# A change to a kernel

A Trainium2 kernel in raw Bass. Each change is traced through the code before it is run; then its result is given, and at the end why.

## The inputs

From the reference program:

~~~python
kernel_name = 'mk_perceiver_d2_seqx_r8_9d4441'
~~~

The reference program's inputs, by name, type and shape:

~~~text
x: float32 [128, 32, 128]
ctx_1024: float32 [128, 257, 128]
L0_xattn_Wk: float32 [128, 128]
L0_xattn_Wv: float32 [128, 128]
L0_xattn_bv: float32 [128]
L0_xattn_Wq: float32 [128, 128]
L0_xattn_bq: float32 [128]
L0_xattn_Wo: float32 [128, 128]
L0_xattn_bo: float32 [128]
L0_attn_Wq: float32 [128, 128]
L0_attn_bq: float32 [128]
L0_attn_Wk: float32 [128, 128]
L0_attn_bk: float32 [128]
L0_attn_Wv: float32 [128, 128]
L0_attn_bv: float32 [128]
L0_attn_Wpos: float32 [128, 128]
L0_attn_Wf: float32 [128, 128]
L0_attn_bf: float32 [128]
L0_attn_u: float32 [16, 8]
L0_attn_v: float32 [16, 8]
L0_attn_gamma: float32 [128]
L0_attn_beta: float32 [128]
L0_ffn_Wg: float32 [128, 8]
L0_ffn_alpha: float32 [8]
L0_ffn_ln_w: float32 [8, 128]
L0_ffn_ln_b: float32 [8, 128]
L0_ffn_fc1_w: float32 [8, 128, 512]
L0_ffn_fc1_b: float32 [8, 512]
L0_ffn_fc2_w: float32 [8, 512, 128]
L0_ffn_fc2_b: float32 [8, 128]
L1_xattn_Wq: float32 [128, 128]
L1_xattn_Wk: float32 [128, 128]
L1_xattn_Wv: float32 [128, 128]
L1_xattn_Wo: float32 [128, 128]
L1_xattn_bo: float32 [128]
L1_attn_w_q: float32 [128, 128]
L1_attn_w_k: float32 [128, 32]
L1_attn_w_v: float32 [128, 32]
L1_attn_w_o: float32 [128, 128]
L1_attn_norm_w: float32 [128]
L1_ffn_router_w: float32 [8, 128]
L1_ffn_w1: float32 [8, 128, 512]
L1_ffn_w2: float32 [8, 512, 128]
~~~

## The kernel

This version passes the check below. Parts that the changes do not touch are left out, as marked.

~~~python
from contextlib import ExitStack
import numpy as np
import concourse.bass as bass
from concourse import mybir
from concourse.alu_op_type import AluOpType as ALU
F32 = mybir.dt.float32
I32 = mybir.dt.int32
U32 = mybir.dt.uint32
ACT = mybir.ActivationFunctionType
AX = mybir.AxisListType
DS = bass.ds
P = 128
D = 128
SEQS, LEN = 128, 32
CTX = 257
B4 = P // LEN
TILES = SEQS // B4
HALF = TILES // 2
H, HD = 16, 8
G, H4 = 4, 4
KC = 86
CHUNKS = ((0, 86), (86, 86), (172, 85))
# ... lines 23 to 85 left out
class Tile:
    def __init__(self, step, p, stage, halves=HALF, unroll=2):
        self.half, self.par, self.unroll = step + (p - stage) // unroll, (p - stage) % unroll, unroll
        self.two = self.par % 2
        self.known = isinstance(step, int)
        self.live = not self.known or 0 <= self.half < halves
# ... lines 92 to 94 left out
    def cols(self, width=P):
        return DS(self.n * width, width) if not self.known else slice(self.n * width, (self.n + 1) * width)
    def nth(self, each=1):
        return (self.n + 1) * each
    def nth_of_pair(self, each=1):
        return (self.half + 1) * each
    def past(self, back=1):
        return not self.known or self.n >= back
# ... lines 103 to 106 left out
    def before(self, back=1, each=1):
        return (self.n + 1 - back) * each
def over_tiles(eng, stages, work, halves=HALF, unroll=2):
    if unroll > 2:
        halves = halves * 2 // unroll
    lag = -(-stages // unroll)
    first = lag + 1
    for step in range(first):
        for p in range(unroll):
            work(lambda s, a=step, b=p: Tile(a, b, s, halves, unroll))
    with eng.Fori(first, halves) as step:
        for p in range(unroll):
            work(lambda s, a=step, b=p: Tile(a, b, s, halves, unroll))
    for step in range(halves, halves + lag):
        for p in range(unroll):
            work(lambda s, a=step, b=p: Tile(a, b, s, halves, unroll))
def each_step(count, work):
    for n in range(count):
        work(n, lambda stage: Tile(n // 2, n % 2, stage))
class Tail:
    def __init__(self, m, name, forms, scratch=None):
        self.m, self.forms = m, forms
        self.bnst, self.mv, self.rstd = scratch or (m.bnst, m.mv, m.rstd)
        self.x_new = m.sem(name + "_x_new")
        self.stats_done = m.sem(name + "_stats_done")
        self.mv_ready = m.sem(name + "_mv_ready")
        self.kept = m.sem(name + "_mv_kept")
        self.pool_step = m.sem(name + "_norm_step")
        self.steps = 1 + 3 * len(forms)
        self.group_steps = 3 + 3 * len(forms)
    def dve(self, dve, t):
# ... lines 138 to 140 left out
        nc.vector.bn_stats(self.bnst[:, t.par, :], m.X[:, t.cols()]).then_inc(self.stats_done, 1)
# ... lines 142 to 172 left out
    def keep(self, dve, t):
# ... lines 174 to 176 left out
        nc.vector.bn_stats(self.bnst[:, t.par, :], m.X[:, t.cols()]).then_inc(self.stats_done, 1)
# ... lines 178 to 197 left out
    def pool(self, pool, t):
# ... lines 199 to 204 left out
        for out, a, b in self.forms:
            r = self.rstd[:, 0:1]
            for n, (dst, x, y, op) in enumerate(((r, mv[:, 1:2], a, ALU.mult), (r, r, b, ALU.add),
                                                 (out[:, t.cols(1)], r, C_POW, ALU.pow))):
# ... lines 209 to 211 left out
        nc.gpsimd.tensor_tensor(m.MEAN[:, t.cols(1)], mv[:, 0:1], m.const[:, C_ONES:C_ONES + 1],
                                ALU.mult).then_inc(self.pool_step, 1)
def normed(m, out, t, factor):
    return m.nc.vector.tensor_scalar(out, m.X[:, t.cols()], m.MEAN[:, t.cols(1)], factor[:, t.cols(1)],
                                     ALU.subtract, ALU.mult)
class Chip:
# ... lines 218 to 223 stand in the diff
    x_in = [m.sem("x_in_a"), m.sem("x_in_b")]
# ... lines 225 to 231 stand in the diff
    ones_row = c[0:1, C_ONES:C_ONES + P]
    ws = m.w
    with nc.Block() as block:
        @block.sync
        def _(sp):
            for n in range(2):
                sp.dma_start(m.X[:, n * 2048:(n + 1) * 2048].rearrange("p (t d) -> p t d", d=D),
# ... lines 239 to 247 stand in the diff
            mm = nc.tensor.matmul
            one = dict(start=True, stop=True)
            mm(m.ps[0][:, 0:D], ws["Wq0"][:, :], ws["Wk0"][:, :], **one)
            mm(m.ps[0][:, D:D + 1], ws["Wk0"][:, :], m.cols[:, m.c_bq0:m.c_bq0 + 1], **one)
            mm(m.ps[1][:, 0:D], ws["Wv0"][:, :], ws["Wo0T"][:, :], **one).then_inc(folded, 1)
            bias = [("bv0", "Wo0T", 0), ("bv_a", "Wf", 1), (None, None, 2)]
            for n, (vec, wt, row) in enumerate(bias):
                dst = m.ps[2 + n][:, 0:D]
                if vec:
                    k = m.colidx[vec]
                    mm(dst, m.cols[:, k:k + 1].broadcast_to([D, P]), ws[wt][:, :], start=True, stop=False)
                mm(dst, ones_row, m.rows[0:1, row * D:(row + 1) * D], start=not vec, stop=True).then_inc(folded, 1)
# ... lines 260 to 263 left out
        def _(dve):
# ... lines 265 to 267 left out
            nc.vector.tensor_copy(m.last_values[:, :], m.ps[6][:, 0:D]).then_inc(last_done, 1)
# ... lines 269 to 274 left out
            for n, dst in enumerate((m.b0, m.bA, m.bX)):
# ... lines 276 to 279 left out
                c[:, C_M16:C_M16 + H].rearrange("p (g h) -> p h g", g=G).unsqueeze(3).broadcast_to(
                    [P, H4, G, LEN]), ALU.mult).then_inc(evac, 1)
            for k, (a, b) in enumerate(((m.colidx["bq_a"], m.colidx["u"]), (m.colidx["bq_a"], m.colidx["v"]))):
                nc.vector.tensor_tensor(m.bqu[:, k:k + 1], m.cols[:, a:a + 1], m.cols[:, b:b + 1],
                                        ALU.add).then_inc(evac, 1)
# ... lines 285 to 298 stand in the diff
    ps = m.ps
# ... lines 300 to 314 stand in the diff
            elif a.past():
                pe.wait_ge(s[read_a], a.before())
            if b.live and b.past():
# ... lines 318 to 343 stand in the diff
                if t.live:
                    pe.wait_ge(s["probs"], t.nth())
                    if t.past():
                        pe.wait_ge(s["pT"], t.before())
                    for c, (k0, rows) in enumerate(CHUNKS):
                        last = nc.tensor.transpose(ps[5][:rows, c * P:(c + 1) * P], prob[:, t.par, k0:k0 + rows], ident)
                    last.then_inc(s["pT_ps"], 1)
                t = at(6)
                if t.live:
                    pe.wait_ge(s["oT"], t.nth())
                    if t.past():
                        pe.wait_ge(tail.x_new, t.before())
                    nc.tensor.matmul(ps[7][:, 0:D], oT[:, t.par, :], m.N0[:, :], start=True, stop=True).then_inc(s["y_ps"], 1)
                t, t2 = at(1), at(9)
                if t.live or t2.live:
                    bank_read(pe, t, t2, "q", "q2")
# ... lines 360 to 362 left out
                if t2.live:
                    pe.wait_ge(s["z2T"], t2.nth())
                    nc.tensor.matmul(ps[2][:, P:2 * P], m.w["Wq_a"][:, :], z2T[:, t2.par, :],
                                     start=True, stop=True).then_inc(s["q2_ps"], 1)
                t = at(5)
                if t.live:
# ... lines 369 to 374 stand in the diff
                    bank_read(pe, t, t2, "zT", "z2T")
                if t.live:
                    pe.wait_ge(s["z"], t.nth())
                    nc.tensor.transpose(ps[0][:, 0:P], z[:, t.par, :], ident).then_inc(s["zT_ps"], 1)
                if t2.live:
                    pe.wait_ge(s["z2"], t2.nth())
                    nc.tensor.transpose(ps[0][:, P:2 * P], z2[:, t2.par, :], ident).then_inc(s["z2T_ps"], 1)
# ... lines 382 to 401 stand in the diff
                if t.live:
                    act.wait_ge(s["q_ps"], t.nth())
                    if t.past(2):
                        act.wait_ge(s["scores"], t.before(2))
                    nc.scalar.activation(qT[:, t.par, :], ps[2][:, 0:P], ACT.Identity, scale=s0,
                                         bias=m.c0[:, 0:1]).then_inc(s["q"], 1)
                if t2.live:
                    nc.scalar.activation(m.QV[:, t2.cols()], ps[2][:, P:2 * P], ACT.Identity,
                                         bias=m.bqu[:, 1:2]).then_inc(s["q2"], 1)
                t = at(2)
                if t.live:
                    act.wait_ge(s["maxed"], t.nth())
                    if t.past(2):
                        act.wait_ge(s["pT_ps"], t.before(2))
                        act.wait_ge(s["recip"], t.before(2))
                    nc.scalar.activation(prob[:, t.par, :], ps[3 + t.par][:, 0:CTX], ACT.Exp,
# ... lines 418 to 420 left out
                if t2.live:
                    act.wait_ge(s["z2T_ps"], t2.nth())
                if t.live:
# ... lines 424 to 426 left out
                    nc.scalar.activation(zT[:, t.par, :], ps[0][:, 0:P], ACT.Copy).then_inc(s["zT"], 1)
                if t2.live:
                    if t2.past(2):
                        act.wait_ge(s["q2_ps"], t2.before(2))
                    nc.scalar.activation(z2T[:, t2.par, :], ps[0][:, P:2 * P], ACT.Identity,
                                         scale=m.cols[:, gamma:gamma + 1],
                                         bias=m.cols[:, beta:beta + 1]).then_inc(s["z2T"], 1)
                t = at(5)
                if t.live:
# ... lines 436 to 438 left out
                    nc.scalar.activation(oT[:, t.par, :], ps[1][:, 0:P], ACT.Copy).then_inc(s["oT"], 1)
                t = at(4)
                if t.live:
                    act.wait_ge(s["o_ps"], t.nth())
                    act.wait_ge(s["recip"], t.nth())
                    if t.past(2):
# ... lines 445 to 454 stand in the diff
                        dve.wait_ge(s["zT_ps"], t.before(2))
                    normed(m, z[:, t.par, :], t, m.RZ).then_inc(s["z"], 1)
                t = at(2)
                if t.live:
                    dve.wait_ge(s["scores"], t.nth())
                    if t.past(2):
                        dve.wait_ge(s["probs"], t.before(2))
                    nc.vector.tensor_reduce(nmax[:, t.par:t.par + 1], ps[3 + t.par][:, 0:CTX], AX.X, ALU.max,
                                            negate=True).then_inc(s["maxed"], 1)
                t = at(3)
                if t.live:
                    dve.wait_ge(s["pT_ps"], t.nth())
                    if t.past(2):
                        dve.wait_ge(s["o_ps"], t.before(2))
                    nc.vector.tensor_copy(pT[:85, t.par, 2, :], ps[5][:85, 2 * P:3 * P])
                    nc.vector.tensor_copy(pT[:KC, t.par, 0:2, :], ps[5][:KC, 0:2 * P]).then_inc(s["pT"], 1)
                    if t.past(2):
                        dve.wait_ge(s["o"], t.before(2))
                    nc.vector.reciprocal(recip[:, t.par:t.par + 1], total[:, t.par:t.par + 1]).then_inc(s["recip"], 1)
                t = at(6)
                if t.live:
                    dve.wait_ge(s["y_ps"], t.nth())
                    dve.wait_ge(s["xb"], t.nth())
                    nc.vector.tensor_tensor(m.X[:, t.cols()], ps[7][:, 0:D], xb[:, t.par, :],
                                            ALU.add).then_inc(tail.x_new, 1)
                    tail.dve(dve, t)
                t = at(7)
                if t.live:
                    dve.wait_ge(tail.pool_step, t.nth(tail.steps))
# ... lines 484 to 493 stand in the diff
                        pool.wait_ge(tail.x_new, t.before(2))
                    nc.gpsimd.tensor_tensor(xb[:, t.par, :], m.X[:, t.cols()], m.b0[:, :], ALU.add).then_inc(s["xb"], 1)
# ... lines 496 to 508 stand in the diff
    moved_a = m.sem("p3_moved_a")
    with ExitStack() as own, nc.Block() as block:
        rows = own.enter_context(nc.sbuf_tensor("p3_rows", [P, 4, H * LEN], F32))
        @block.tensor
        def _(pe):
            for i in range(LEN):
# ... lines 515 to 517 left out
                last = nc.tensor.matmul(bank[:, :, 0:i + 1], m.QV[:, i::LEN], m.ptab[:, :, LEN - i:LEN + 1],
                                        start=True, stop=(i == LEN - 1))
                if i < LEN - 1:
                    last = nc.tensor.matmul(bank[:, :, i + 1:LEN], m.QV[:, i + 1::LEN], m.ptab[:, :, 0:LEN - 1 - i],
                                            start=False, stop=True)
                last.then_inc(done, 1)
        @block.vector
        def _(dve):
            for i in range(0, LEN, 2):
# ... lines 527 to 529 left out
                nc.vector.tensor_copy(rows[:, i % 4, :], ps[i % 8][:, :]).then_inc(moved, 1)
        @block.scalar
        def _(act):
            for i in range(1, LEN, 2):
# ... lines 534 to 536 left out
                nc.scalar.activation(rows[:, i % 4, :], ps[i % 8][:, :], ACT.Copy).then_inc(moved_a, 1)
        @block.sync
        def _(sp):
            for i in range(LEN):
                sp.wait_ge(moved_a if i % 2 else moved, i // 2 + 1)
                sp.dma_start(m.bd_dram[:, :, i, :], rows[:, i % 4, :].rearrange(
# ... lines 543 to 545 left out
class Routing:
    GROUP = 4
    READY = 8
    AFTER = 16
    TOP = 12
    def __init__(self, m, name, layer, sb, own, tail, turned_ps, logit_ps, rank_ps, o_ps, zT_ps):
# ... lines 552 to 555 left out
        self.o_done, self.zT_done = o_ps, zT_ps
        self.s = {n: m.sem(name + "_" + n) for n in (
            "loaded", "z", "zT_ps", "zT", "logit_ps", "logits", "rev", "top", "sum", "carry", "rank_ps", "ranked", "prod",
            "slotf", "slot", "dest", "pad", "x", "count_ps", "step", "exp", "mapped", "gaps", "pads")}
        self.scattered = m.sem(name + "_scattered")
        part = lambda n, shape, dt=F32: own.enter_context(nc.sbuf_tensor(name + "_" + n, shape, dt))
# ... lines 562 to 578 left out
        self.full, self.before = part("full", [P, E, TILES]), part("before", [P, E, E])
# ... lines 580 to 595 left out
    def sp_gaps(self, sp):
        m, s = self.m, self.s
        sp.wait_ge(s["gaps"], 1)
        for e in range(E):
            n = sp.value_load(self.count_i[0:1, e:e + 1], min_val=0, max_val=TOKENS)
            sp.dma_start(m.xs_dram[DS(n + e * REGION, P), :], self.pad[:, e, :]).then_inc(s["mapped"], 16)
# ... lines 602 to 627 left out
    def pe_turn(self, pe, n):
        m, s = self.m, self.s
        g, j = self.group_at(n, 2, 2)
        if g is not None:
# ... lines 632 to 634 left out
            for i in range(2):
                t = 2 * pair + i
                pe.wait_ge(s["z"], t + 1)
                last = m.nc.tensor.transpose(self.turned_ps[:, i * P:(i + 1) * P], self.z[:, t % self.GROUP, :],
                                             m.const[:, C_ID:C_ID + P])
            last.then_inc(s["zT_ps"], 1)
    def pe_logits(self, pe, n):
        m, s = self.m, self.s
        g, j = self.group_at(n, 3, 2)
        if g is not None:
# ... lines 645 to 650 left out
            for i in range(2):
                col = (2 * j + i) * E
                last = m.nc.tensor.matmul(self.logit_ps[:, col:col + E], self.zT[:, pair % 2, i * P:(i + 1) * P],
                                          self.wg[:, :], start=True, stop=True)
            last.then_inc(s["logit_ps"], 1)
# ... lines 656 to 683 left out
    def act_tags(self, act):
        m = self.m
        for k in range(TOPK):
            where = m.const[:, C_DEST:C_DEST + TOPK * TILES].rearrange("p (t k) -> p t k", k=TOPK)[:, :, k]
            m.nc.scalar.activation(self.x[:, :, k, D], where, ACT.Copy).then_inc(self.s["dest"], 1)
    def act_turned(self, act, n, newest):
        s = self.s
        g, j = self.group_at(n, 2, 2)
        if g is not None:
# ... lines 693 to 698 left out
            self.m.nc.scalar.activation(self.zT[:, pair % 2, :], self.turned_ps, ACT.Copy).then_inc(s["zT"], 1)
# ... lines 700 to 709 left out
    def act_slots(self, act, n):
        s = self.s
        g, j = self.group_at(n, 7)
        if g is not None:
            w = TOPK * self.GROUP
            act.wait_ge(s["slotf"], g + 1)
            self.m.nc.scalar.activation(self.slot[:, g * w:(g + 1) * w], self.slotf[:, g % 2, :], ACT.Copy).then_inc(s["slot"], 1)
# ... lines 717 to 763 left out
        l, r, eq, at = self.logits[:, :, :], self.rest[:, :, :], self.same[:, :, :], self.spot[:, :]
# ... lines 765 to 786 left out
        r, eq, at = self.rest[:, :, :], self.same[:, :, :], self.spot[:, :]
# ... lines 788 to 837 left out
        count_i, full, before, job = self.count_i, self.full, self.before, self.job
# ... lines 839 to 895 left out
def self_attention(m, name, relative):
    nc, ps, c = m.nc, m.ps, m.const
# ... lines 898 to 903 left out
    ident = c[:, C_ID:C_ID + P]
    col = lambda n: m.cols[:, m.colidx[n]:m.colidx[n] + 1]
    scale = float(D if relative else HD) ** -0.5
    STEPS = TILES + Routing.AFTER
    quad = m.quad[:, :].rearrange("p (g n) -> p g n", g=G)
    zT_ps, oT_ps = ps[4][:, 0:P], ps[4][:, P:2 * P]
    q_ps, k_ps, q2_ps = ps[5][:, 0:P], ps[5][:, P:2 * P], ps[5][:, 2 * P:3 * P]
    v_ps, o_ps = ps[6], ps[7]
    y_ps = quad[:, 0, P:2 * P]
    FOLDS = range(16, 16 + E)
    with ExitStack() as own, nc.Block() as block:
        sb = lambda n, shape: own.enter_context(nc.sbuf_tensor(name + "_" + n, shape, F32))
# ... lines 916 to 921 left out
        mx, recip = sb("mx", [P, 2, H]), sb("recip", [P, 2, H])
        o, oT, xb, zres = (sb(n, [P, 2, P]) for n in ("o", "oT", "xb", "zres"))
# ... lines 924 to 937 left out
        def _(sp):
            by_rows = m.bd_dram.rearrange("s h i n -> s (h i) n")
            def work(n, at):
                t = at(2)
                if t.live:
                    if t.past(2):
                        sp.wait_ge(s["summed"], t.before(2))
                    sp.dma_start(bd[:, t.par, :].rearrange("p (b n) -> p b n", b=B4),
                                 by_rows[t.cols(B4)].rearrange("b p n -> p b n")).then_inc(bd_in[t.par], 16)
                    if 1 <= t.n <= E:
                        load_expert(m, sp, 0, t.n - 1, s["experts_in"])
                    if t.n == 1:
                        for dst, src in ((m.ln_w, "ln_wT"), (m.ln_b, "ln_bT"), (m.b1, "b1_T")):
                            sp.dma_start(dst[:, :], m.a[src]).then_inc(s["experts_in"], 16)
                    if t.n == E + 1:
                        sp.dma_start(m.bias[:, :].rearrange("p (e f) -> p e f", e=E)[:, :, 0:D],
                                     m.a["b2"].rearrange("p (e d) -> p e d", e=E)).then_inc(s["experts_in"], 16)
# ... lines 955 to 960 left out
        def _(pe):
            mm = nc.tensor.matmul
            def work(n, at):
                t = at(3)
                if t.live:
# ... lines 966 to 971 left out
                    for b in range(B4):
                        for g in range(G):
                            rows, keys = slice(32 * g, 32 * g + 32), slice(b * LEN, (b + 1) * LEN)
                            last = mm(quad[:, g, keys], q_all[rows, t.par, b], kT[rows, t.par, keys],
# ... lines 976 to 993 left out
                if t.live:
                    if t.past():
                        pe.wait_ge(s["v"], t.before(1, H4))
                    for b in range(B4):
                        last = mm(v_ps[:, b * D:(b + 1) * D], zT4[:, t.par, b], wv, start=True, stop=True)
# ... lines 999 to 1017 left out
                if relative and n in FOLDS:
                    e = FOLDS.index(n)
                    pe.wait_ge(s["experts_in"], 16 * (2 * E + 4))
                    for k in range(e * FC, (e + 1) * FC):
                        last = mm(bias_ps[:, k:k + 1], m.w1[:, k * P:(k + 1) * P], m.ln_b[:, e:e + 1],
# ... lines 1023 to 1026 left out
                if t.live:
                    pe.wait_ge(s["pT"], t.nth())
                    pe.wait_ge(s["v"], t.nth(H4))
                    for b in range(B4):
                        for g in range(G):
                            w, n = H4 * (HD + 1), b * G + g
                            last = mm(o_ps[b * LEN:(b + 1) * LEN, g * w:(g + 1) * w],
# ... lines 1034 to 1039 left out
        def _(act):
            def work(n, at):
# ... lines 1042 to 1075 left out
                if t.live:
# ... lines 1077 to 1080 left out
                    for h in range(H4):
                        rows = slice(h * LEN, (h + 1) * LEN)
# ... lines 1083 to 1095 left out
        def _(dve):
# ... lines 1097 to 1108 left out
            def work(n, at):
# ... lines 1110 to 1184 left out
        def _(pool):
            def work(n, at):
                routing.pool_tail(pool, n)
                routing.pool_scatter(pool, n, 0)
                t = at(3)
                if t.live:
                    pool.wait_ge(s["maxed"], t.nth())
                    sc = by_head(score[:, t.par, :])
                    nc.gpsimd.tensor_tensor(sc, sc, mx[:, t.par, :].unsqueeze(2).broadcast_to([P, H, LEN]),
                                            ALU.subtract).then_inc(s["shifted"], 1)
                t = at(4)
                if t.live:
                    if t.past(2):
                        pool.wait_ge(tail.x_new, t.before(2))
                    if relative:
                        more = m.bA[:, :]
                    else:
                        pool.wait_ge(s["zres"], t.nth())
                        more = zres[:, t.par, :]
                    nc.gpsimd.tensor_tensor(xb[:, t.par, :], m.X[:, t.cols()], more, ALU.add).then_inc(s["xb"], 1)
                routing.pool_scatter(pool, n, 1)
# ... lines 1206 to 1208 left out
def relative_attention(m):
    self_attention(m, "p4", True)
def causal_attention(m):
    self_attention(m, "p8", False)
def cross_many_heads(m):
    nc, ps, c = m.nc, m.ps, m.const
    LAST = 2 * P
# ... lines 1216 to 1219 left out
    ctx_in = [m.sem("p6_ctx_in_a"), m.sem("p6_ctx_in_b")]
# ... lines 1221 to 1224 left out
    ident = c[:, C_ID:C_ID + P]
# ... lines 1226 to 1232 left out
    with ExitStack() as own, nc.Block() as block:
        sb = lambda n, shape: own.enter_context(nc.sbuf_tensor("p6_" + n, shape, F32))
        ctxT = sb("ctxT", [P, 2, B4, CTX])
        z, zT, oT, xb = (sb(n, [P, 2, P]) for n in ("z", "zT", "oT", "xb"))
# ... lines 1237 to 1243 left out
        halves, recip = sb("halves", [P, 2, LEN]), sb("recip", [P, LEN])
# ... lines 1245 to 1248 left out
        last_values = m.vl_dram.rearrange("(t b) (g e) -> g t b e", b=B4, g=G)
        def seq(t, b, back=0):
            return t.unit(b, back, B4)
        def past(t, b, back):
            return t.past_unit(b, back, B4)
        @block.sync
        def _(sp):
            def work(at):
                t = at(0)
                if t.live:
                    if t.past(2):
                        sp.wait_ge(joined.x_new, t.before(2))
                    sp.dma_start(y[:, t.par, :], results[t.cols(), :]).then_inc(y_in[t.par], 16)
                t = at(2)
                if t.live:
                    if t.past(2):
                        sp.wait_ge(s["kv_ps"], t.before(2, B4))
                    sp.dma_start(ctxT[:, t.par], m.ctxT_dram[:, t.cols(B4 * CTX)].rearrange(
                        "d (b k) -> d b k", k=CTX)).then_inc(ctx_in[t.par], 16)
                    if t.past(2):
                        sp.wait_ge(s["sums_ps"], t.before(2, B4))
                    for g in range(G):
                        sp.dma_start(vl[32 * g:32 * g + 1, t.par, :, g, :], last_values[g:g + 1, DS(t.n, 1)].rearrange(
                            "g a b e -> g (a b) e")).then_inc(vl_in[t.par], 16)
                    if t.known and 1 <= t.n <= E:
                        load_expert(m, sp, 1, t.n - 1, experts_in)
# ... lines 1275 to 1278 left out
        def _(pe):
            mm = nc.tensor.matmul
            def scores_turned(t, b, following):
# ... lines 1282 to 1289 left out
                for n in range(2):
                    for g in range(G):
                        rows = slice(32 * g, 32 * g + 32)
                        mm(out[g][:, n * P:(n + 1) * P], kT[rows, b, n * P:(n + 1) * P], q_all[rows, t.par, b],
                           start=True, stop=False, tile_position=(32 * g, 0))
                    for g in range(G):
                        two = slice(32 * g, 32 * g + 2)
                        last = mm(out[g][:, n * P:(n + 1) * P], second[two, :], nmT[two, b % 2, :],
# ... lines 1298 to 1306 left out
            def weigh(t, b):
# ... lines 1308 to 1325 left out
                for g in range(G):
                    last = mm(out[g], ones[:, 0:32], pS[:, b % 2, g, :],
# ... lines 1328 to 1336 left out
            def scores(t, b):
# ... lines 1338 to 1344 left out
                for g in range(G):
                    rows = slice(32 * g, 32 * g + 32)
                    last = mm(scores_in(b)[g // 2][:, g % 2, 0:CTX], q_all[rows, t.par, b], kT[rows, b, :],
                              start=True, stop=True, tile_position=(32 * g, 0))
                last.then_inc(s["scores"], 1)
            def keys_and_values(t, b):
# ... lines 1351 to 1354 left out
                for n in range(2):
                    last = mm(ps[6][:, LAST + n * P:LAST + (n + 1) * P], ctxT[:, t.par, b, n * P:(n + 1) * P],
# ... lines 1357 to 1364 left out
            def steps(at):
                cur, nxt, prev = at(3), at(2), at(4)
                for b in range(B4):
# ... lines 1368 to 1390 left out
                    if b == 2 and prev.live:
                        pe.wait_ge(s["oT"], seq(prev, B4 - 1))
                        bank_read(cur, prev, b)
                        mm(misc_ps, oT[:, prev.par, :], m.w["WoT_x"][:, :], start=True, stop=True).then_inc(s["y_ps"], 1)
            over_tiles(pe, 4, steps)
        @block.scalar
        def _(act):
            first_rows = c[:, C_FIRST_ROWS:C_FIRST_ROWS + 1]
            def steps(at):
                cur, nxt = at(3), at(2)
                for b in range(B4):
# ... lines 1402 to 1410 left out
                    if t.live:
# ... lines 1412 to 1415 left out
                        nc.scalar.activation(nmT[:, u % 2, :], max_ps, ACT.Copy).then_inc(s["mT"], 1)
# ... lines 1417 to 1422 left out
                    if t.live:
# ... lines 1424 to 1427 left out
                        nc.scalar.activation(kv[:, u, :].rearrange("p (k n) -> p k n", k=2)[:, :, 0:LAST], kv_ps,
                                             ACT.Copy).then_inc(s["kv"], 1)
            over_tiles(act, 4, steps)
        @block.vector
        def _(dve):
# ... lines 1433 to 1440 left out
            def finish(t, b):
                dve.wait_ge(s["masked"], seq(t, b))
                if past(t, b, 1):
                    dve.wait_ge(s["oT"], seq(t, b, 1))
# ... lines 1445 to 1447 left out
                nc.vector.reciprocal(recip[:, :], halves[:, 1, :]).then_inc(s["recip"], 1)
                dve.wait_ge(s["recip"], seq(t, b))
                if b == 0 and t.past(2):
                    dve.wait_ge(s["y_ps"], t.before(2))
                nc.vector.tensor_tensor(oT[:, t.par, b * LEN:(b + 1) * LEN], halves[:, 0, :], recip[:, :],
                                        ALU.mult).then_inc(s["oT"], 1)
            def largest(t, b):
                dve.wait_ge(s["scores"], seq(t, b))
                if past(t, b, 2):
                    dve.wait_ge(s["mT_ps"], seq(t, b, 2))
                for bank, cols, most, near in zip(scores_in(b), (0, 2 * LEN), ("most_a", "most_b"), ("near_a", "near_b")):
                    top, end = (nm[:, b % 2, cols + k:cols + 2 * LEN:LEN] for k in (1, 0))
                    nc.vector.tensor_reduce(top, bank[:, :, 0:CTX], AX.X, ALU.max, negate=True).then_inc(s[most], 1)
                    dve.wait_ge(s[most], seq(t, b))
                    nc.vector.tensor_tensor(end, bank[:, :, LAST], top, ALU.add).then_inc(s[near], 1)
            def steps(at):
                cur, nxt, prev = at(3), at(2), at(4)
                for b in range(B4):
# ... lines 1466 to 1490 left out
                    if b == 2 and prev.live:
                        dve.wait_ge(s["y_ps"], prev.nth())
                        dve.wait_ge(s["xb"], prev.nth())
# ... lines 1494 to 1506 left out
        def _(pool):
            def steps(at):
                cur, nxt, prev = at(3), at(2), at(4)
                for b in range(B4):
                    t, u = (cur, b + 3) if b + 3 < B4 else (nxt, b + 3 - B4)
                    if t.live:
                        if past(t, u, 4):
                            pool.wait_ge(s["scores"], seq(t, u, 4))
# ... lines 1515 to 1525 left out
                    if b == 0 and t.live:
                        pool.wait_ge(y_in[t.par], t.nth_of_pair(16))
# ... lines 1528 to 1535 left out
                    if b == 1 and prev.live:
                        if prev.past(2):
                            pool.wait_ge(tail.x_new, prev.before(2))
                        nc.gpsimd.tensor_tensor(xb[:, prev.par, :], m.X[:, prev.cols()], m.bX[:, :], ALU.add).then_inc(s["xb"], 1)
# ... lines 1540 to 1557 left out
def experts(m, name, layer):
    nc, ps = m.nc, m.ps
    s = {n: m.sem(name + "_" + n) for n in ("xT_ps", "xT", "w", "h_ps", "h", "aT", "y_ps", "y", "dest", "go")}
    SETS = 8
    FIRST, SECOND, STAGES = 1, 4, 6
    HALVES = JOBS // 2
    x_in = [m.sem(name + f"_x_in{n}") for n in range(SETS)]
    scattered = [m.sem(name + f"_scattered{n}") for n in range(SETS)]
    gelu = ACT.Gelu_apprx_tanh if layer == 0 else ACT.Gelu
    ident = m.const[:, C_ID:C_ID + P]
    biased = layer == 0
    with ExitStack() as own, nc.Block() as block:
        sb = lambda n, shape: own.enter_context(nc.sbuf_tensor(name + "_" + n, shape, F32))
# ... lines 1571 to 1582 left out
        def _(sp):
            def work(at):
                t = at(0)
                if t.live:
                    if t.past(SETS):
                        sp.wait_ge(s["xT_ps"], t.before(SETS))
                        sp.wait_ge(s["dest"], t.before(SETS))
                    row = sp.value_load(m.job_row[0:1, t.cols(1)], min_val=0, max_val=SPARE + (E - 1) * P)
                    sp.dma_start(x[:, t.par, :], m.xs_dram[DS(row, P), :]).then_inc(x_in[t.par], 16)
            over_tiles(sp, STAGES, work, HALVES, SETS)
        @block.gpsimd
        def _(pool):
            def work(at):
                t = at(6)
                if t.live:
                    pool.wait_ge(s["y"], t.nth())
                    pool.wait_ge(s["dest"], t.nth())
                    if t.past():
                        pool.wait_ge(s["go"], t.before())
                    nc.gpsimd.tensor_tensor(tiny[:, :], m.const[:, 0:1], m.const[:, 0:1], ALU.mult).then_inc(s["go"], 1)
                    nc.gpsimd.indirect_dma_start(
                        m.ys_dram[:, :], bass.IndirectOffsetOnAxis(ap=dest[:, t.par:t.par + 1], axis=0),
                        y[:, t.par, :], None).then_inc(scattered[t.par], 16)
            over_tiles(pool, STAGES, work, HALVES, SETS)
            for sem in scattered:
                pool.wait_ge(sem, 16 * JOBS // SETS)
        @block.tensor
        def _(pe):
            held = []
            def work(at):
                p = at(0).par
                if p == 0:
                    held[:] = experts_of(mybir.EngineType.PE, at(0).half, SECOND)
                t = at(SECOND)
                if t.live:
                    pe.wait_ge(s["aT"], t.nth())
                    if t.past(2):
                        pe.wait_ge(s["y"], t.before(2))
                    for f in range(FC):
                        last = nc.tensor.matmul(ps[6 + t.two][:, 0:D], aT[:, t.two, f * P:(f + 1) * P],
                                                m.w2[:, DS(held[p] + f * D, D)], start=(f == 0), stop=(f == FC - 1))
                    last.then_inc(s["y_ps"], 1)
                t = at(1)
                if t.live:
                    pe.wait_ge(x_in[t.par], t.nth_of_pair(16))
                    if t.past(2):
                        pe.wait_ge(s["xT"], t.before(2))
                    nc.tensor.transpose(ps[t.two][:, 0:P], x[:, t.par, 0:D], ident).then_inc(s["xT_ps"], 1)
                t = at(2)
                if t.live:
                    pe.wait_ge(s["xT"], t.nth())
                    pe.wait_ge(s["w"], t.nth())
                    if t.past(2):
                        pe.wait_ge(s["h" if biased else "aT"], t.before(2))
                    for f in range(FC):
                        last = nc.tensor.matmul(ps[2 + t.two][:, f * P:(f + 1) * P], w[:, t.two, f * P:(f + 1) * P],
                                                xT[:, t.two, :], start=True, stop=True)
                    last.then_inc(s["h_ps"], 1)
            over_tiles(pe, STAGES, work, HALVES, SETS)
        @block.scalar
        def _(act):
            def work(at):
                t = at(3)
                if t.live:
                    act.wait_ge(s["h" if biased else "h_ps"], t.nth())
                    if t.past(2):
                        act.wait_ge(s["y_ps"], t.before(2))
                    nc.scalar.activation(aT[:, t.two, :], h[:, t.two, :] if biased else ps[2 + t.two][:, :],
                                         gelu).then_inc(s["aT"], 1)
                t = at(1)
                if t.live:
                    act.wait_ge(s["xT_ps"], t.nth())
                    if t.past(2):
                        act.wait_ge(s["h_ps"], t.before(2))
                    nc.scalar.activation(xT[:, t.two, :], ps[t.two][:, 0:P], ACT.Copy).then_inc(s["xT"], 1)
                    act.wait_ge(x_in[t.par], t.nth_of_pair(16))
                    if t.past(SETS):
                        act.wait_ge(scattered[t.par], t.half * 16)
                    nc.scalar.activation(dest[:, t.par:t.par + 1], x[:, t.par, D:D + 1], ACT.Copy).then_inc(s["dest"], 1)
            over_tiles(act, STAGES, work, HALVES, SETS)
        @block.vector
        def _(dve):
            held = []
            def work(at):
                p = at(0).par
                if p == 0:
                    held[:] = experts_of(mybir.EngineType.DVE, at(0).half, FIRST)
                t = at(SECOND)
                if t.live:
                    dve.wait_ge(s["y_ps"], t.nth())
                    if t.past(SETS):
                        dve.wait_ge(scattered[t.par], t.half * 16)
                    if biased:
                        nc.vector.tensor_tensor(y[:, t.par, :], ps[6 + t.two][:, 0:D], m.bias[:, DS(held[p], D)],
                                                ALU.add).then_inc(s["y"], 1)
                    else:
                        nc.vector.tensor_scalar(y[:, t.par, :], ps[6 + t.two][:, 0:D], 1.0, None,
                                                ALU.mult).then_inc(s["y"], 1)
                t = at(FIRST)
                if t.live:
                    if t.past(2):
                        dve.wait_ge(s["h_ps"], t.before(2))
                    nc.vector.tensor_scalar(w[:, t.two, :], m.w1[:, DS(held[p + SECOND - FIRST], F)], 1.0, None,
                                            ALU.mult).then_inc(s["w"], 1)
                t = at(2)
                if t.live and biased:
                    dve.wait_ge(s["h_ps"], t.nth())
                    if t.past(2):
                        dve.wait_ge(s["aT"], t.before(2))
                    by_chunk = lambda ap: ap.rearrange("p (f n) -> p f n", f=FC)
                    nc.vector.tensor_tensor(by_chunk(h[:, t.two, :]), by_chunk(ps[2 + t.two][:, :]),
                                            m.bias[:, DS(held[p + SECOND - 2] + D, FC)].unsqueeze(2).broadcast_to(
                                                [P, FC, P]), ALU.add).then_inc(s["h"], 1)
            over_tiles(dve, STAGES, work, HALVES, SETS)
def combine(m, name):
    nc = m.nc
    GROUP = 4
    added = m.sem(name + "_added")
    y_in = [m.sem(name + f"_y_in{n}") for n in range(TILES // GROUP)]
    x_new, stored = m.sem(name + "_x_new"), m.sem(name + "_stored")
    with ExitStack() as own, nc.Block() as block:
        y = own.enter_context(nc.sbuf_tensor(name + "_y", [P, TILES, TOPK * D], F32))
# ... lines 1705 to 1720 left out
        def _(dve):
            for n in range(TILES // GROUP):
                dve.wait_ge(y_in[n], 16)
                tiles = range(n * GROUP, (n + 1) * GROUP)
                for k, sem in ((0, added), (1, x_new)):
                    for t in tiles:
# ... lines 1727 to 1730 left out
                        nc.vector.scalar_tensor_tensor(x, y[:, t, k * D:(k + 1) * D], gates[:, g:g + 1], x, ALU.mult,
                                                       ALU.add).then_inc(sem, 1)
def experts_one(m):
    experts(m, "m0_experts", 0)
def experts_two(m):
    experts(m, "m1_experts", 1)
    m.end_pass()
    combine(m, "m1_combine")
def build(nc, a, out, upto=99):
    m = Chip()
    m.nc = nc
    with ExitStack() as ctx:
        in_use = []
        def sem(name):
            in_use.append(nc.alloc_semaphore(name=name))
            return in_use[-1]
        def end_pass():
# ... lines 1748 to 1754 stand in the diff
        m.ps = [m.six[:, n * 512:(n + 1) * 512] for n in range(6)]
        m.ps += [ctx.enter_context(nc.psum_tensor(f"bank{n}", [P, 512], F32)) for n in range(6, 8)]
        m.X = sb("X", [P, TILES * D])
        m.MEAN, m.RZ, m.RN = sb("MEAN", [P, TILES]), sb("RZ", [P, TILES]), sb("RN", [P, TILES])
        m.const = sb("const", [P, C_ALL])
        m.bnst, m.mv, m.rstd = sb("bnst", [P, 2, 6]), sb("mv", [P, 2, 2]), sb("rstd", [P, 4])
# ... lines 1761 to 1773 left out
        m.cols, m.rows = sb("cols", [P, len(COLS)]), sb("rows", [1, 3 * D])
        m.colidx = {n: k for k, n in enumerate(COLS)}
        m.c_bq0 = m.colidx["bq0"]
        m.w = {n: sb("w_" + n, [P, w]) for n, w in WEIGHTS.items()}
        m.setup_loads = [(m.const[:, :], a["const"]), (m.cols[:, :], a["cols"]), (m.rows[:, :], a["rows"])]
        m.setup_loads += [(m.w[n][:, :], a[n]) for n in WEIGHTS]
        m.x_dram = a["x"].rearrange("(t b) i d -> t (b i) d", b=B4)
        m.ctxT_dram, m.ctxN_dram = a["ctxT"], a["ctxN"]
        m.bd_dram = nc.dram_tensor("bd_scores", [SEQS, H4, LEN, G * LEN], F32).ap()
        m.xs_dram = nc.dram_tensor("expert_inputs", [SPARE + E * P, WIDTH], F32).ap()
        m.ys_dram = nc.dram_tensor("expert_outputs", [TOPK * TOKENS + PADS * P, D], F32).ap()
        m.vl_dram = nc.dram_tensor("last_values", [SEQS, D], F32).ap()
# ... lines 1786 to 1794 stand in the diff
WEIGHTS = {"Wq0": 128, "Wk0": 128, "Wv0": 128, "Wo0T": 128, "Wq_a": 128, "Wk_a": 128, "Wv_a": 128,
           "Wpos": 128, "Wf": 128, "WqT_x": 128, "WkT_x": 128, "WvT_x": 128, "WoT_x": 128,
           "w_q": 128, "w_k": 128, "w_v": 128, "w_o": 128, "ctx_last": 128}
def lay_out(i):
    f = {k: np.asarray(v) for k, v in i.items()}
    ctx = f["ctx_1024"]
    order = np.concatenate([np.arange(c, CTX, 3) for c in range(3)])
    padded = np.concatenate([ctx, np.zeros((SEQS, 1, D), np.float32)], 1)
    a = {
        "x": f["x"],
        "ctxT": ctx[:, order].transpose(2, 0, 1).reshape(D, SEQS * CTX),
        "ctxN": padded.reshape(TILES, B4, KC, 3, D).transpose(0, 2, 1, 3, 4).reshape(TILES, KC, B4 * 3 * D),
        "ctx_last": ctx[:, order[CTX - 1]].T,
        "const": shape_constants(),
        "cols": np.stack([f["L0_xattn_bq"], f["L0_xattn_bv"], f["L0_attn_bv"], f["L0_attn_bq"], f["L0_attn_bk"],
                          f["L0_attn_u"].reshape(-1), f["L0_attn_v"].reshape(-1), f["L0_attn_gamma"],
                          f["L0_attn_beta"], f["L1_attn_norm_w"]], 1),
        "rows": np.concatenate([f["L0_xattn_bo"], f["L0_attn_bf"], f["L1_xattn_bo"]])[None],
# ... lines 1813 to 1832 left out
~~~

## The check

Each version is built for the chip and then run in the instruction-level simulator with its race detector on. The run must end, and the outputs must be finite and agree with the reference within bounds. A version can fail by a data race, a semaphore race, a deadlock, NaN or inf, wrong values, a read of memory that it has not written, or a refusal by the build. The simulator fills memory that was never written with NaN and refuses most reads of bytes that still belong to an earlier tile.

## Change 1, to the kernel above

~~~diff
--- before.py
+++ after.py
@@ -218,6 +218,11 @@
     pass
 def sinks(m, which):
     return {"z": (m.RZ, C_Z, C_Z + 1), "ln": (m.RN, C_LN, C_LN + 1), "rms": (m.RN, C_RMS, C_RMS + 1)}[which]
+RING, BY_ROWS = 4, B4 - 1
+def context_columns(m, n):
+    return m.ctxT_dram[:, n * B4 * CTX:(n + 1) * B4 * CTX].rearrange("d (b k) -> d b k", k=CTX)
+def context_rows(m, n):
+    return m.ctxN_dram[n:n + 1].rearrange("a p (b c d) -> p (a b) c d", b=B4, c=3)[:, 0:BY_ROWS]
 def setup_pass(m):
     nc = m.nc
     loaded = m.sem("weights_loaded")
@@ -225,7 +230,7 @@
     folded = m.sem("folded")
     evac = m.sem("fold_evacuated")
     zeroed = m.sem("setup_zeroed")
-    last_done, last_stored = m.sem("setup_last_values"), m.sem("setup_last_stored")
+    last_done = m.sem("setup_last_values")
     tail = Tail(m, "setup", [sinks(m, "z")])
     loads = m.setup_loads
     c = m.const
@@ -239,9 +244,10 @@
                              m.x_dram[n * 16:(n + 1) * 16].rearrange("t p d -> p t d")).then_inc(x_in[n], 16)
             for dst, src in loads:
                 sp.dma_start(dst, src).then_inc(loaded, 16)
+            for n in range(RING):
+                sp.dma_start(m.ctxT[:, n], context_columns(m, n)).then_inc(m.columns_in[n], 16)
             sp.wait_ge(last_done, 1)
-            sp.dma_start(m.vl_dram[:, :], m.last_values[:, :]).then_inc(last_stored, 16)
-            sp.wait_ge(last_stored, 16)
+            sp.dma_start(m.vl_dram[:, :], m.last_values[:, :]).then_inc(m.last_stored, 16)
         @block.tensor
         def _(pe):
             pe.wait_ge(loaded, 16 * len(loads))
@@ -285,14 +291,16 @@
         @block.gpsimd
         def _(pool):
             pool.wait_ge(loaded, 16 * len(loads))
+            for n in range(RING):
+                pool.dma_start(m.ctxN[:, n, 0:BY_ROWS], context_rows(m, n)).then_inc(m.rows_in[n], 16)
             tail.pool_all(pool)
 def cross_one_head(m):
     nc = m.nc
-    ctx_in = [m.sem("p1_ctx_in_a"), m.sem("p1_ctx_in_b")]
-    rows_in = [m.sem("p1_rows_in_a"), m.sem("p1_rows_in_b")]
+    ctxT, ctxN, columns_in, rows_in = m.ctxT, m.ctxN, m.columns_in, m.rows_in
+    m.in_use.extend(columns_in + rows_in + [m.last_stored])
     s = {n: m.sem("p1_" + n) for n in (
         "zT_ps", "zT", "q_ps", "q", "scores", "maxed", "probs", "pT_ps", "pT", "o_ps", "o", "oT_ps", "oT", "y_ps",
-        "recip", "xb", "z", "z2", "z2T_ps", "z2T", "q2_ps", "q2")}
+        "recip", "xb", "rows_ps", "rows", "z", "z2", "z2T_ps", "z2T", "q2_ps", "q2")}
     gamma, beta = m.colidx["gamma"], m.colidx["beta"]
     tail = Tail(m, "p1", [sinks(m, "ln")])
     ident = m.const[:, C_ID:C_ID + P]
@@ -300,15 +308,15 @@
     s0 = float(D) ** -0.5
     with ExitStack() as own, nc.Block() as block:
         sb = lambda n, shape: own.enter_context(nc.sbuf_tensor("p1_" + n, shape, F32))
-        ctxT = sb("ctxT", [P, 2, B4, CTX])
-        ctxN = sb("ctxN", [KC, 2, B4, 3, D])
         z, o, zT, qT, oT = sb("z", [P, 2, D]), sb("o", [P, 2, D]), sb("zT", [P, 2, P]), sb("qT", [P, 2, P]), sb("oT", [P, 2, P])
         prob = sb("prob", [P, 2, CTX])
         pT = sb("pT", [KC, 2, 3, P])
         xb = sb("xb", [P, 2, D])
         z2, z2T = sb("z2", [P, 2, D]), sb("z2T", [P, 2, P])
         nmax, total, recip = sb("nmax", [P, 2]), sb("total", [P, 4]), sb("recip", [P, 2])
-        STAGES = 9
+        STEPS = TILES + 9
+        ring = lambda t: t.n % RING
+        landed = lambda t: 16 * (t.n // RING + 1)
         def bank_read(pe, a, b, read_a, read_b):
             if a.known and not a.live:
                 pe.wait_ge(s[read_a], TILES)
@@ -318,26 +326,25 @@
                 pe.wait_ge(s[read_b], b.before())
         @block.sync
         def _(sp):
-            def work(at):
+            def work(n, at):
                 t = at(0)
-                if t.live:
-                    if t.past(2):
-                        sp.wait_ge(s["scores"], t.before(2))
-                    sp.dma_start(ctxT[:, t.par], m.ctxT_dram[:, t.cols(B4 * CTX)].rearrange(
-                        "d (b k) -> d b k", k=CTX)).then_inc(ctx_in[t.par], 16)
-            over_tiles(sp, 2, work)
+                if t.live and t.past(RING):
+                    sp.wait_ge(s["rows_ps"], t.before(RING))
+                    sp.dma_start(ctxT[:, ring(t)], context_columns(m, t.n)).then_inc(columns_in[ring(t)], 16)
+            each_step(TILES, work)
+            sp.wait_ge(m.last_stored, 16)
         @block.tensor
         def _(pe):
-            def work(at):
+            def work(n, at):
                 t = at(2)
                 if t.live:
                     pe.wait_ge(s["q"], t.nth())
-                    pe.wait_ge(ctx_in[t.par], t.nth_of_pair(16))
+                    pe.wait_ge(columns_in[ring(t)], landed(t))
                     if t.past(2):
                         pe.wait_ge(s["probs"], t.before(2))
                     for b in range(B4):
                         last = nc.tensor.matmul(ps[3 + t.par][b * LEN:(b + 1) * LEN, 0:CTX],
-                                                qT[:, t.par, b * LEN:(b + 1) * LEN], ctxT[:, t.par, b, :],
+                                                qT[:, t.par, b * LEN:(b + 1) * LEN], ctxT[:, ring(t), b, :],
                                                 start=True, stop=True, tile_position=(0, b * LEN))
                     last.then_inc(s["scores"], 1)
                 t = at(3)
@@ -369,6 +376,8 @@
                     pe.wait_ge(s["o"], t.nth())
                     if t.past():
                         pe.wait_ge(s["oT"], t.before())
+                    if at(3).live:
+                        pe.wait_ge(s["rows"], at(3).nth())
                     nc.tensor.transpose(ps[1][:, 0:P], o[:, t.par, :], ident).then_inc(s["oT_ps"], 1)
                 t, t2 = at(0), at(8)
                 if t.live or t2.live:
@@ -382,20 +391,36 @@
                 t = at(4)
                 if t.live:
                     pe.wait_ge(s["pT"], t.nth())
-                    pe.wait_ge(rows_in[t.par], t.nth_of_pair(16))
+                    pe.wait_ge(rows_in[ring(t)], landed(t))
+                    pe.wait_ge(s["rows"], t.nth())
                     if t.past():
                         pe.wait_ge(s["o"], t.before())
                     for c, (_, rows) in enumerate(CHUNKS):
                         for b in range(B4):
                             last = nc.tensor.matmul(ps[6][b * LEN:(b + 1) * LEN, 0:D],
                                                     pT[:rows, t.par, c, b * LEN:(b + 1) * LEN],
-                                                    ctxN[:rows, t.par, b, c, :], start=(c == 0), stop=(c == 2),
+                                                    ctxN[:rows, ring(t), b, c, :], start=(c == 0), stop=(c == 2),
                                                     tile_position=(0, b * LEN))
                     last.then_inc(s["o_ps"], 1)
-            over_tiles(pe, STAGES, work)
+                t = at(2)
+                if t.live:
+                    if at(5).live:
+                        pe.wait_ge(s["oT"], at(5).nth())
+                    for c, (k0, rows) in enumerate(CHUNKS):
+                        last = nc.tensor.transpose(ps[1][:rows, (c + 1) * P:(c + 2) * P],
+                                                   ctxT[:, ring(t), BY_ROWS, k0:k0 + rows], ident)
+                    last.then_inc(s["rows_ps"], 1)
+            each_step(STEPS, work)
         @block.scalar
         def _(act):
-            def work(at):
+            def work(n, at):
+                t = at(3)
+                if t.live:
+                    act.wait_ge(s["rows_ps"], t.nth())
+                    if t.past(RING):
+                        act.wait_ge(s["o_ps"], t.before(RING))
+                    nc.scalar.activation(ctxN[:, ring(t), BY_ROWS].rearrange("p c d -> p (c d)"), ps[1][:KC, P:4 * P],
+                                         ACT.Copy).then_inc(s["rows"], 1)
                 t, t2 = at(1), at(9)
                 if t2.live:
                     act.wait_ge(s["q2_ps"], t2.nth())
@@ -445,10 +470,10 @@
                         act.wait_ge(s["oT_ps"], t.before(2))
                     nc.scalar.activation(o[:, t.par, :], ps[6][:, 0:D], ACT.Copy,
                                          scale=recip[:, t.par:t.par + 1]).then_inc(s["o"], 1)
-            over_tiles(act, STAGES, work)
+            each_step(STEPS, work)
         @block.vector
         def _(dve):
-            def work(at):
+            def work(n, at):
                 t = at(0)
                 if t.live:
                     if t.past(2):
@@ -484,10 +509,10 @@
                     if t.past(2):
                         dve.wait_ge(s["z2T_ps"], t.before(2))
                     normed(m, z2[:, t.par, :], t, m.RN).then_inc(s["z2"], 1)
-            over_tiles(dve, STAGES, work)
+            each_step(STEPS, work)
         @block.gpsimd
         def _(pool):
-            def work(at):
+            def work(n, at):
                 t = at(4)
                 if t.live:
                     if t.past(2):
@@ -496,13 +521,11 @@
                 t = at(6)
                 if t.live:
                     tail.pool(pool, t)
-                t = at(2)
-                if t.live:
-                    if t.past(2):
-                        pool.wait_ge(s["o_ps"], t.before(2))
-                    pool.dma_start(ctxN[:, t.par], m.ctxN_dram[DS(t.n, 1)].rearrange(
-                        "a p (b c d) -> p (a b) c d", b=B4, c=3)).then_inc(rows_in[t.par], 16)
-            over_tiles(pool, STAGES, work)
+                t = at(1)
+                if t.live and t.past(RING):
+                    pool.wait_ge(s["o_ps"], t.before(RING))
+                    pool.dma_start(ctxN[:, ring(t), 0:BY_ROWS], context_rows(m, t.n)).then_inc(rows_in[ring(t)], 16)
+            each_step(STEPS, work)
 def relative_scores(m):
     nc, ps = m.nc, m.ps
     done, moved, stored = m.sem("p3_done"), m.sem("p3_moved"), [m.sem(f"p3_stored{n}") for n in range(4)]
@@ -1748,7 +1771,7 @@
             nc.clear_and_free_semaphores(in_use)
             in_use.clear()
             nc.all_engine_barrier()
-        m.sem, m.end_pass = sem, end_pass
+        m.sem, m.end_pass, m.in_use = sem, end_pass, in_use
         sb = lambda name, shape, dt=F32: ctx.enter_context(nc.sbuf_tensor("sb_" + name, shape, dt))
         m.six = ctx.enter_context(nc.psum_tensor("six", [P, 6 * 512], F32))
         m.quad = m.six[:, 0:4 * 512]
@@ -1786,9 +1809,17 @@
         m.last_values = sb("last_values", [SEQS, D])
         m.last_keys = sb("last_keys", [P, SEQS])
         m.out_dram = out.rearrange("(t b) i d -> t (b i) d", b=B4)
-        passes = [setup_pass, cross_one_head, relative_scores, relative_attention,
-                  experts_one, cross_many_heads, causal_attention, experts_two]
-        for f in passes[:upto]:
+        m.last_stored = nc.alloc_semaphore(name="last_values_stored")
+        m.columns_in = [nc.alloc_semaphore(name=f"columns_in_{n}") for n in range(RING)]
+        m.rows_in = [nc.alloc_semaphore(name=f"rows_in_{n}") for n in range(RING)]
+        with ExitStack() as first_two:
+            m.ctxT = first_two.enter_context(nc.sbuf_tensor("ctxT_ring", [P, RING, B4, CTX], F32))
+            m.ctxN = first_two.enter_context(nc.sbuf_tensor("ctxN_ring", [KC, RING, B4, 3, D], F32))
+            for f in (setup_pass, cross_one_head)[:upto]:
+                f(m)
+                m.end_pass()
+        passes = [relative_scores, relative_attention, experts_one, cross_many_heads, causal_attention, experts_two]
+        for f in passes[:max(0, upto - 2)]:
             f(m)
             m.end_pass()
 COLS = ("bq0", "bv0", "bv_a", "bq_a", "bk_a", "u", "v", "gamma", "beta", "norm_w")
~~~

### Trace

1. Hunks in order.
 - New helpers `RING = 4`, `BY_ROWS = 3`, `context_columns` and `context_rows`.
 - Setup: `last_stored` becomes `m.last_stored` and its wait leaves. SP issues four loads into `m.ctxT`. Pool issues four loads into `m.ctxN[:, n, 0:3]`.
 - Pass p1: two-slot buffers become rings. New semaphores `rows_ps` and `rows`. All five engines move to `each_step`.
 - SP: the refill waits on `rows_ps`, then `m.last_stored` at the end.
 - PE: scores and output matmuls index `ring(t)`. The oT transpose waits on `rows`. A new block transposes sequence 3 into `ps[1]` columns 128 to 511.
 - ACT: a new copy from `ps[1][:KC, P:4 * P]` into `ctxN[:, ring, 3]`.
 - Pool: the refill moves to `at(1)`.
 - build: nine semaphores and two tensors are scoped to the first two passes.

2. Shapes. `context_columns(m, n)` is [128, 4, 257], equal to `m.ctxT[:, n]`. `context_rows` gives [86, 4, 3, 128] cut to [86, 3, 3, 128], equal to `m.ctxN[:, n, 0:3]`. Per partition the rings take 4·4·257·4 = 16448 and 4·4·3·128·4 = 24576 bytes, twice the former two-slot buffers. The total cannot be formed, since many allocations are left out. The `with ExitStack()` frees both before `relative_scores`.

3. Semaphore lifetime. The nine come from `nc.alloc_semaphore`, not `m.sem`, so the setup `end_pass` does not clear them. `m.in_use.extend(columns_in + rows_in + [m.last_stored])` puts them into the list cleared after p1. `in_use.clear()` keeps the same list object, so `m.in_use` stays valid. The last columns and rows loads are waited for by PE, and `last_stored` by `sp.wait_ge(m.last_stored, 16)`. No clear overtakes an increment.

4. Ring of columns. Tile 4 refills slot 0 after `rows_ps >= 1`; tile 17 after `rows_ps >= 14`; tile 31 after 28. Do the score matmuls also finish before the refill? Scores of a tile precede its `rows_ps` transposes in the PE stream, and the Trainium skill (TensorE: Matmul & The Clock Gate) states that matmuls start and complete in program order. The one wait covers both readers. `landed(t)` is 16, 80 and 128 for tiles 0, 17 and 31, with one load per slot in flight. Closed.

5. Ring of rows. At step n pool refills for tile n-1 after `o_ps >= n - 4`, which is the output of tile n-5, the slot's former user. ACT writes row group 3 under the same `t.before(RING)`. PE waits on `rows_in` and on `s["rows"], t.nth()` before reading. No gap here.

6. Could the new waits deadlock? At PE step n the oT transpose waits for `rows` of tile n-3. ACT makes that copy first in its own step n, from `rows_ps` issued at PE step n-1 and `o_ps` of tile n-7. The new PE block, last in step n, waits for `oT` of tile n-5. ACT copies that after `q_ps`, `maxed` and `zT_ps`, whose PE work comes earlier in step n. Step 40 is the last and serves `at(9)` with tile 31. No cycle appears.

7. Bank `ps[1]` is now shared by the oT transpose, the oT copy, the row transposes and the row copy. Before PE overwrites columns 128 to 511 for tile t at step t+2, the ACT copy of tile t-1 must have ended. Which wait says so? The new block itself has only
`if at(5).live: pe.wait_ge(s["oT"], at(5).nth())`.
The wait on `rows` for tile t-1 sits in the oT block, under that block's `t = at(5)` with `if t.live`:
`if at(3).live: pe.wait_ge(s["rows"], at(3).nth())`.

8. A middle trip, step 20: `at(5)` is tile 15, live. PE waits `rows >= 18`, so tile 17 has been copied, then later transposes tile 18. The wait on `oT >= 16` orders the oT copy as well. Ordered. Last trip, step 33: `at(3)` is tile 30, so `rows >= 31` precedes the transposes of tile 31. Ordered.

9. First trips. Step 2: PE transposes tile 0 and `rows_ps` becomes 1. Step 3: `at(5)` is tile -2 and `at(4)` is tile -1, both dead, so neither `rows` wait is issued. The new block transposes tile 1 into the same columns, with its `oT` wait skipped too. ACT copies tile 0 at the head of its step 3, after `rows_ps >= 1`.

10. Does some other wait at PE step 3 reach past that copy? Scores of tile 1 need `q >= 2`, from ACT step 2. The transposes of `prob` need `probs >= 1`, from ACT step 2. `bank_read` on `q` needs 2, and on `zT` needs 3, both from ACT step 2. The z transpose needs `z >= 4` from DVE, whose step 3 waits on `zT_ps >= 2`. The operand wait of the q matmul is left out; the zT of tile 2 that it consumes is also an ACT step 2 product. Nothing printed depends on ACT step 3.

11. So the ACT read of tile 0 and the PE write of tile 1 touch the same bytes of bank 1 unordered. Step 4 repeats it: `at(4)` is tile 0 and gives only `rows >= 1`, while the transposes of tile 2 need the copy of tile 1, and `at(5)` is tile -1. The Trainium skill (PSUM) says that a matmul write and a ScalarE read in one bank and quadrant are not arbitrated and raise a collision. The fault lies in the fill steps alone.

12. A second suspicion: the copy reads 86 rows of all three chunks, but chunk 2 has 85 rows, so `ps[1][85, 384:512]` is written by no printed line. The setup fold writes only `ps[1][:, 0:D]`. The older `pT` copy splits off `[:85]` for exactly that chunk. The copied values go to `ctxN[85, ring, 3, 2, :]`, which the matmul skips through `ctxN[:rows, ...]`, so outputs stay clean. Whether an omitted setup line, such as the one behind `zeroed`, writes those bytes cannot be seen. If none does, this copy reads words at tile 0 that nothing has written.

13. Weighing. The missing order at steps 3 and 4 follows from printed waits and holds on every schedule. The unwritten row is likely but rests partly on omitted lines, and could be met first as NaN or as an unwritten read. Wrong values and deadlock find no support. The forecast is failure, most probably reported as a race on PSUM bank 1 between the copy of tile 0 and the transposes of tile 1.

Verdict before the run: it fails with a data race (chance of passing: 6 in 100).

### Result

The version read memory that it had not written, or went out of bounds.

~~~text
RuntimeError: Attempt to read data for psum tensor six (id: 1) accessed memory that's partially uninitialized
~~~

## Trying a fix

Step 12: the message names `six`, which holds `ps[1]`; chunk 2 writes 85 rows, while the copy reads `ps[1][:KC, P:4 * P]`, 86 rows. A repair must copy only written rows. Steps 9 to 11 also stand: `rows` must be awaited in the block that overwrites the bank.

~~~diff
--- before.py
+++ after.py
@@ -405,4 +405,6 @@
                 t = at(2)
                 if t.live:
+                    if t.past():
+                        pe.wait_ge(s["rows"], t.before())
                     if at(5).live:
                         pe.wait_ge(s["oT"], at(5).nth())
@@ -420,5 +422,6 @@
                     if t.past(RING):
                         act.wait_ge(s["o_ps"], t.before(RING))
-                    nc.scalar.activation(ctxN[:, ring(t), BY_ROWS].rearrange("p c d -> p (c d)"), ps[1][:KC, P:4 * P],
+                    nc.scalar.activation(ctxN[:85, ring(t), BY_ROWS, 2, :], ps[1][:85, 3 * P:4 * P], ACT.Copy)
+                    nc.scalar.activation(ctxN[:, ring(t), BY_ROWS, 0:2].rearrange("p c d -> p (c d)"), ps[1][:KC, P:3 * P],
                                          ACT.Copy).then_inc(s["rows"], 1)
                 t, t2 = at(1), at(9)
~~~

Both copies now read exactly the rows that the transposes write, and the increment on the second follows the first in the ScalarE queue. At PE step 3 the new wait asks for `rows >= 1`, which ACT supplies at the head of its step 3 from the `rows_ps` of PE step 2, so no cycle forms. The buffers keep their sizes. What remains is a fault hidden behind the first, such as a semaphore carried over from setup or an operand in an omitted line. Chance of passing: 83 in 100.

The patched version passed the check.

The pass confirms that the narrower copies clear the refusal and that both edits run without deadlock; no run tested either edit alone, and the patched version was not run on a chip. The patch cures. It gives up the single wide copy. "must copy only written rows" and "must be awaited in the block" are too strong: initializing the missing row, or an earlier PE wait for the same count, would also do.

## Why change 1 failed

The refusal of a read of unwritten PSUM words, which comes from the message and the check, decides the case. Before the change the DMA filled all of `ctxN` from an array padded by a zero row, so no such copy existed.

On a chip this read looks harmless: the PSUM page says old data simply persists, and `ctxN[:rows, ring(t), b, c, :]` with 85 rows never feeds those words to a matmul. The narrower copies therefore answer the check and change no output there; what the patch mends for a chip is the order at steps 3 and 4.

The trace in hindsight. Step 13 went wrong in ranking. It put the race first although step 12 had the exact partition and columns. Step 12 left open "Whether an omitted setup line ... writes those bytes cannot be seen". The refusal answers that no line had written all of them, and the printed code had pointed there: the existing `pT` evacuation splits at `[:85, t.par, 2, :]` for the same 85-row chunk. The read is the same whether or not PE's tile 1 transposes run first, since they too leave that partition of chunk 2 unwritten.

The race of steps 9 to 11 stands on the printed waits, but no run reported it. The patched version orders those steps with `pe.wait_ge(s["rows"], t.before())`. From step 5 on, while `at(5)` and `at(2)` are both live, the oT block already asks for the same count, so the new wait adds order only at steps 3 and 4. On a chip the race could be a bank collision by the PSUM page. The deciding steps 7, 9, 10 and 12 hold when recounted.

To carry over. When one wide copy reads several chunks out of PSUM, compare its partition count with each chunk's written rows: a short chunk can leave words that nothing has written, and the checker refuses to read them even if no later matmul uses them.
